# A change to a kernel

A Trainium2 kernel in raw Bass for eight cores. Each change is traced through the code before it is run; then its result is given, and at the end why.

## The inputs

From the reference program:

~~~python
kernel_name = 'mk_recurrent_d1_jaxref_2048_e7dc9e'
def setup_inputs(seed: int = 0):
    np.random.seed(seed)
    _w = jnp.asarray
    def _L0_attn_setup():
        import jax, jax.numpy as jnp
        import numpy as np
        import math
        DIM = 2048
        NUM_HEADS = 32
        HEAD_DIM = DIM // NUM_HEADS
        SEQ_LEN = 2048
        BATCH = 2
        ROPE_BASE = 10000.0
        def apply_rope(inputs, positions):
            head_dim = inputs.shape[-1]
            fraction = 2.0 * jnp.arange(head_dim // 2, dtype=inputs.dtype) / head_dim
            timescale = ROPE_BASE ** fraction
            sinusoid = positions[:, None] / timescale[None, None, :]
            sinusoid = sinusoid[..., None]
            sin = jnp.sin(sinusoid)
            cos = jnp.cos(sinusoid)
            first, second = jnp.split(inputs, 2, axis=-1)
            return jnp.concatenate([first * cos - second * sin, second * cos + first * sin], axis=-1)
        key = jax.random.key(seed)
        ks = jax.random.split(key, 9)
        s = 0.02
        inp = {'x': jax.random.normal(ks[0], (BATCH, SEQ_LEN, DIM), dtype=jnp.float32), 'wq_w': jax.random.normal(ks[1], (DIM, DIM), dtype=jnp.float32) * s, 'wq_b': jnp.zeros((DIM,), dtype=jnp.float32), 'wk_w': jax.random.normal(ks[2], (DIM, DIM), dtype=jnp.float32) * s, 'wk_b': jnp.zeros((DIM,), dtype=jnp.float32), 'wv_w': jax.random.normal(ks[3], (DIM, DIM), dtype=jnp.float32) * s, 'wv_b': jnp.zeros((DIM,), dtype=jnp.float32), 'wo_w': jax.random.normal(ks[4], (DIM, DIM), dtype=jnp.float32) * s, 'wo_b': jnp.zeros((DIM,), dtype=jnp.float32)}
        return inp
    _L0_attn_in = _L0_attn_setup()
    def _L0_ffn_setup():
        import jax, jax.numpy as jnp
        import numpy as np
        EPS = 1e-08
        def _quantize(w):
            gamma = jnp.mean(jnp.abs(w))
            return jnp.clip(jnp.round(w / (gamma + EPS)), -1.0, 1.0)
        def _bitlinear(x, w):
            return jnp.matmul(x, _quantize(w).T)
        key = jax.random.key(seed)
        k1, k2, k3, k4 = jax.random.split(key, 4)
        d, h = (2048, 5632)
        x = jax.random.normal(k1, (4, 2048, d), dtype=jnp.float32)
        w1 = jax.random.normal(k2, (h, d), dtype=jnp.float32)
        w2 = jax.random.normal(k3, (h, d), dtype=jnp.float32)
        w3 = jax.random.normal(k4, (d, h), dtype=jnp.float32)
        return {'x': x, 'w1': w1, 'w2': w2, 'w3': w3}
    _L0_ffn_in = _L0_ffn_setup()
    _d = {
        "L0_attn_x": _L0_attn_in["x"],
        "L0_attn_wq_w": _L0_attn_in["wq_w"],
        "L0_attn_wq_b": _L0_attn_in["wq_b"],
        "L0_attn_wk_w": _L0_attn_in["wk_w"],
        "L0_attn_wk_b": _L0_attn_in["wk_b"],
        "L0_attn_wv_w": _L0_attn_in["wv_w"],
        "L0_attn_wv_b": _L0_attn_in["wv_b"],
        "L0_attn_wo_w": _L0_attn_in["wo_w"],
        "L0_attn_wo_b": _L0_attn_in["wo_b"],
        "L0_ffn_w1": _L0_ffn_in["w1"],
        "L0_ffn_w2": _L0_ffn_in["w2"],
        "L0_ffn_w3": _L0_ffn_in["w3"],
    }
    _x0 = _d["L0_attn_x"]
    _d["L0_attn_x"] = jax.random.normal(jax.random.fold_in(jax.random.key(seed), 1), (8, 2048, 2048), dtype=_x0.dtype)
    del _x0
    return _d
~~~

## The kernel

This version passes the check below. Parts that the changes do not touch are left out, as marked.

~~~python
import contextlib
import numpy as np
import ml_dtypes
import concourse.bass as bass
import concourse.mybir as mybir
from concourse.bass_utils import run_bass_kernel_spmd
F32 = mybir.dt.float32
BF16 = mybir.dt.bfloat16
FP8 = mybir.dt.float8e4
AF = mybir.ActivationFunctionType
ALU = mybir.AluOpType
AX = mybir.AxisListType
L, D, H, NH = 2048, 2048, 5632, 32
LT, DT, HT, NP = L // 128, D // 128, H // 128, NH // 2
SPP = 20
NS = NP * SPP
NG = 2 * HT * 2
STEP = [(qb, kt0, kt0 == 0, kt0 + 2 == 4 * qb + 4) for qb in range(4) for kt0 in range(0, 4 * qb + 4, 2)]
BLOCK_END = {}
for _p in range(NP):
    for _i, _s in enumerate(STEP):
        if _s[3]:
            BLOCK_END[_p * SPP + _i] = 4 * _p + _s[0]
DIAG = [i for i in range(NS) if STEP[i % SPP][1] >= 4 * STEP[i % SPP][0]]
MASKS_TO = {s: n + 1 for n, s in enumerate(DIAG)}
RING, BANK, BEFORE = [], [], []
_last, _next = [-1, -1], 0
def _use(kind, p, a, bank):
    RING.append((kind, p, a))
    BANK.append(bank)
    BEFORE.append(-1)
    return len(RING) - 1
def _follow(r):
    BEFORE[r] = _last[BANK[r]]
    _last[BANK[r]] = r
def _item(kind, p, a, norm=None):
    global _next
    b, _next = _next, 1 - _next
    if norm is None:
        r = _use(kind, p, a, b)
        _follow(r)
        return [(r, 0, DT)]
    rn = _use(norm[0], norm[1], 0, 1 - b)
    r = _use(kind, p, a, b)
    _follow(r)
    _follow(rn)
    return [(r, 0, DT // 2), (rn, 0, 1), (r, DT // 2, DT)]
PRE = {}
for _lt in range(LT):
    PRE[_lt] = []
    if _lt >= 1 and _lt % 4 == 0:
        PRE[_lt] += _item("q", 0, _lt // 4 - 1) + _item("k", 0, _lt // 4 - 1)
    if 1 <= _lt <= 10:
        PRE[_lt] += _item("V", 0, _lt - 1)
PRE[LT - 1] += (_item("q", 0, 3) + _item("k", 0, 3) + _item("V", 0, 10, ("nq", 0)) + _item("V", 0, 11, ("nk", 0))
                + _item("V", 0, 12, ("b1", 0)) + _item("V", 0, 13, ("b2", 0)) + _item("V", 0, 14)
                + _item("V", 0, 15))
FILL = {s: [] for s in range(NS)}
ENDS = {s: [] for s in range(NS)}
for _p in range(NP - 1):
    _v = _p < 12
    _n, _g, _k = _p + 1, _p // 4 + 1, (_p % 4) * 4
    seq = [_item("q", _n, 0), _item("q", _n, 1), _item("q", _n, 2), _item("q", _n, 3), _item("k", _n, 0),
           _item("k", _n, 1, ("nq", _n)), _item("k", _n, 2), _item("k", _n, 3)]
    if _v:
        seq += [_item("V", _g, _k, ("nk", _n)), _item("V", _g, _k + 1, ("b1", _n)),
                _item("V", _g, _k + 2, ("b2", _n)), _item("V", _g, _k + 3)]
    _x = 0
    for _r, _a, _b in [piece for item in seq for piece in item]:
# ... lines 70 to 85 left out
def ends_of(pieces):
    return [r for r, a, b in pieces if b in (1, DT)]
NR = len(RING)
USE = {u: r for r, u in enumerate(RING)}
PIECE = {}
for _r, (_kind, _p, _a) in enumerate(RING):
    if _kind in "qk" and len(_kind) == 1:
        PIECE[_kind, _p, _a] = len(PIECE)
ROTS = {s: [] for s in range(NS + 4)}
for _s in range(NS):
    for _r in ENDS[_s]:
        if RING[_r][0] in ("q", "k"):
            ROTS[_s + 2].append(RING[_r])
GAM = {}
for _s in range(NS):
    if (_s // SPP) % 4 and _s % SPP not in (9, 13, 16, 17) and len(GAM) < NG:
        GAM[_s] = len(GAM)
assert len(GAM) == NG
EXTRA = {ht: [] for ht in range(HT)}
for _ht in range(21):
    EXTRA[_ht] = [("g3", j) for j in range(44 * _ht // 21, 44 * (_ht + 1) // 21)]
    EXTRA[_ht + 22] = [("w3", j) for j in range(44 * _ht // 21, 44 * (_ht + 1) // 21)]
STAGE = [("w1", 0), ("w2", 0)]
TILES_OF = {}
for _ht in range(HT):
    _n0 = len(STAGE)
    _e = EXTRA[_ht]
    if _ht + 1 < HT:
        STAGE += [("w1", _ht + 1)] + _e[:1] + [("w2", _ht + 1)] + _e[1:]
    TILES_OF[_ht] = list(range(_n0, len(STAGE)))
NQ_TO, NG3_TO = [], []
for _w, _j in STAGE:
    NQ_TO.append((NQ_TO[-1] if NQ_TO else 0) + (_w != "g3"))
    NG3_TO.append((NG3_TO[-1] if NG3_TO else 0) + (_w == "g3"))
STAGE_NO = {t: k for k, t in enumerate(STAGE)}
NSTAGE = len(STAGE)
def unit(it):
    return it + (it >= 88)
def build_nc():
    nc = bass.Bass("TRN2", target_bir_lowering=False, detect_race_conditions=False)
    def ext(name, sh, dt=F32):
        return nc.dram_tensor(name, sh, dt, kind="ExternalInput")
    def internal(name, sh, dt):
        return nc.dram_tensor(name, sh, dt, kind="Internal")
# ... lines 130 to 140 left out
    out_t = nc.dram_tensor("out", [L, D], F32, kind="ExternalOutput")
    ctx_d = internal("ctx_d", [NP * 128, L], BF16)
    sum_d = internal("sum_d", [2, 2048], F32)
# ... lines 144 to 147 left out
    def sem(name):
        return es.enter_context(nc.semaphore(name))
    def sems(name, n):
        return [sem(f"{name}{i}") for i in range(n)]
    def sb(name, sh, dt):
        return es.enter_context(nc.sbuf_tensor(name, sh, dt))
# ... lines 154 to 159 left out
    gacc = sb("gacc", [128, NG + HT], F32)
# ... lines 161 to 174 left out
    TOP = nc.sbuf_top
    BASE = TOP - 204800
    def at(name, sh, dt, off):
        return nc.alloc_sbuf_tensor_at(name, sh, dt, offset=BASE + off)
    nc.sbuf_top = BASE
    XNT = at("XNT", [128, DT * L], BF16, 0)
    VB = [at(f"VB{i}", [128, LT * 512], BF16, 65536 + i * 16384) for i in range(2)]
    WV = at("WV", [128, DT * 512], BF16, 98304)
    WQK = [at(f"WQK{i}", [128, 2 * DT * 128], BF16, 114688 + i * 8192) for i in range(2)]
    RAW = at("RAW", [128, 2 * L], BF16, 131072)
    SWP = at("SWP", [128, L], BF16, 139264)
    ROT0 = at("ROT0", [128, 2 * L], BF16, 143360)
    CTXO = [at(f"CTXO{i}", [128, 512], BF16, 151552 + i * 1024) for i in range(2)]
    ROT1 = at("ROT1", [128, 2 * L], BF16, 155648)
    ROT = [ROT0, ROT1]
    PB = [at(f"PB{i}", [128, 2048], BF16, 163840 + i * 4096) for i in range(2)]
    CTXS = [at(f"CTXS{i}", [128, 512], F32, o) for i, o in enumerate((172032, 174080, 153600))]
    SUMS = [at("SUMS0", [128, 512], F32, 176128), sums1]
    RB = at("RB", [128, 512], F32, 178176)
    GST = [at(f"GST{i}", [128, 1024], F32, 180224 + i * 4096) for i in range(2)]
    TAB = at("TAB", [128, 2 * L], BF16, 188416)
    SQ = [at(f"SQ{i}", [128, L], BF16, 196608 + i * 4096) for i in range(2)]
    XB = [at(f"XB{i}", [128, D], F32, o) for i, o in enumerate((81920, 90112, 155648, 163840, 180224))]
    XNB = [at(f"XNB{i}", [128, D], BF16, 172032 + i * 4096) for i in range(2)]
    LNJ = at("LNJ", [128, D], BF16, 151552)
    WO_PLACE = ([98304 + i * 4096 for i in range(4)] + [65536 + i * 4096 for i in range(4)]
                + [114688 + i * 4096 for i in range(4)] + [131072, 135168, 143360, 147456])
    WO = [at(f"WO{i}", [128, D], BF16, o) for i, o in enumerate(WO_PLACE)]
    BO = at("BO", [128, D], BF16, 139264)
    CTXL = [at(f"CTXL{i}", [128, NP * 256], BF16, o) for i, o in enumerate((188416, 81920, 90112))]
    SOUT = [at(f"SOUT{i}", [128, 1024], BF16, 196608 + i * 2048) for i in range(4)]
    W3R = at("W3R", [128, HT * D], FP8, 65536)
    WST = [at(f"WST{i}", [128, 2048], F32, 155648 + i * 8192) for i in range(3)]
    T8 = [at(f"T8_{i}", [128, 2 * DT * 128], FP8, 180224 + i * 4096) for i in range(2)]
    HIDS = [at(f"HIDS{i}", [128, 512], BF16, 188416 + i * 1024) for i in range(8)]
    SIG = [at(f"SIG{i}", [128, 512], BF16, 196608 + i * 1024) for i in range(4)]
    GJ = at("GJ", [128, 2048], BF16, 200704)
    HL = [at(f"HL{i}", [128, HT * 256], BF16, o) for i, o in enumerate((155648, 0, 22528))]
    XT = [at(f"XT{i}", [128, 1024], F32, 45056 + i * 4096) for i in range(4)]
    ST = [at(f"ST{i}", [128, 1024], BF16, 61440 + i * 2048) for i in range(2)]
    OT = [at(f"OT{i}", [128, 1024], F32, 180224 + i * 4096) for i in range(2)]
    GT = [at(f"GT{i}", [128, 1024], BF16, 196608 + i * 2048) for i in range(2)]
    def banks(group):
        with contextlib.ExitStack() as g:
            return [g.enter_context(nc.psum_tensor(n, sh, dt)) for n, sh, dt in group]
# ... lines 220 to 223 left out
    PSC, R = [psA, psB], [R0, R1]
    PP = banks([(f"PP{i}", [128, 1024], F32) for i in range(4)])
    POS = [PP[2], PP[0], PP[1]]
    l_cb, l_cf, l_bq, l_bv, l_bo, l_x = sem("l_cb"), sem("l_cf"), sem("l_bq"), sem("l_bv"), sem("l_bo"), sems("l_x", 5)
    l_wqk, l_wv, l_wo = sems("l_wqk", 2), sem("l_wv"), sem("l_wo")
    l_tab0, l_tab, l_swp, l_g = (sem("l_tab0"), sem("l_tab"), sems("l_swp", 4),
                                        sems("l_g", 2))
    l_ctx, l_st, l_hl, l_hlf = sems("l_ctx", 3), sems("l_st", 3), sems("l_hl", 3), sem("l_hlf")
    l_xt, l_s = sems("l_xt", 4), sems("l_s", 2)
    h_1, h_2, h_3, h_4 = sems("h_1", 2), sems("h_2", 2), sems("h_3", 2), sems("h_4", 2)
    s_ctx, s_s, s_hid, s_out = sems("s_ctx", 4), sems("s_s", 4), sems("s_hid", 8), sems("s_out", 2)
    p_tr, p_ring, p_s, p_pv, p_o, p_th = (sem("p_tr"), sem("p_ring"), sem("p_s"), sem("p_pv"), sem("p_o"),
                                          sem("p_th"))
    p_x1, p_up, p_dn = sem("p_x1"), sem("p_up"), sem("p_dn")
    a_st, a_sum, a_std, a_exp, a_sig, a_g3, a_g = (sem("a_st"), sem("a_sum"), sem("a_std"), sem("a_exp"),
                                                   sem("a_sig"), sem("a_g3"), sem("a_g"))
    v_init, v_nm, v_rs, v_xn, v_xnt = sem("v_init"), sem("v_nm"), sem("v_rs"), sem("v_xn"), sem("v_xnt")
    v_ring, v_sq, v_rm, v_rot, v_pr = sem("v_ring"), sem("v_sq"), sem("v_rm"), sem("v_rot"), sem("v_pr")
    v_mask, v_zero, v_cev, v_sev, v_ra, v_rcp, v_scl = (sem("v_mask"), sem("v_zero"), sem("v_cev"),
                                                        sem("v_sev"), sem("v_ra"), sem("v_rcp"), sem("v_scl"))
    v_gam, v_gs, v_th, v_oev, v_qg, v_q = (sem("v_gam"), sem("v_gs"), sem("v_th"), sem("v_oev"), sem("v_qg"),
                                           sem("v_q"))
    v_up, v_gm, v_out = sem("v_up"), sem("v_gm"), sem("v_out")
    o_rt = sem("o_rt")
    def rot_cols(m, lb):
        c = (m == "k") * L + lb * 512
        return slice(c, c + 512)
    def sync_program(e):
        def load_x(t):
            e.dma_start(out=XB[t % 5][:, :], in_=x_in.ap()[t * 128:(t + 1) * 128, :]).then_inc(l_x[t % 5], 16)
        def swaps(kind, p, lb):
            n = PIECE[kind, p, lb]
            e.wait_ge(v_ring, USE[kind, p, lb] + 1)
            if n >= 4:
                e.wait_ge(v_rot, n - 3)
            c = (n % 4) * 512
            for q in range(4):
                src = (q ^ 1) * 32
                e.dma_start(out=SWP[q * 32:q * 32 + 32, c:c + 512],
                            in_=RAW[src:src + 32, rot_cols(kind, lb)]).then_inc(l_swp[n % 4], 16)
        def load_tab(p):
            if p >= 1:
                e.wait_ge(v_rot, 8 * p)
            e.dma_start(out=TAB[:, :], in_=rope_in.ap()[p * 128:(p + 1) * 128, :]).then_inc(l_tab, 16)
        def block_steps(s):
            b = BLOCK_END.get(s - 3)
            if b is not None:
                e.wait_ge(v_sev, b + 1)
                e.dma_start(out=sum_d.ap()[b % 2:b % 2 + 1, :].rearrange("a (g c) -> (a g) c", g=4),
                            in_=bass.AP(SUMS[b % 2], 0, [[32 * 512, 4], [1, 512]])).then_inc(h_1[b % 2], 16)
            b = BLOCK_END.get(s - 4)
            if b is not None:
                e.wait_ge(h_1[b % 2], 16 * (b // 2 + 1))
                if b >= 2:
                    e.wait_ge(v_ra, b - 1)
                e.dma_start(out=bass.AP(rsm, (b % 2) * 16, [[32, 128], [4, 4], [1, 4]]),
                            in_=bass.AP(sum_d, (b % 2) * 2048, [[4, 128], [512, 4], [1, 4]])).then_inc(h_2[b % 2], 16)
            b = BLOCK_END.get(s - 7)
            if b is not None:
                e.wait_ge(v_rcp, b + 1)
                e.dma_start(out=bass.AP(rec_d, (b % 2) * 1024, [[4, 128], [512, 2], [1, 4]]),
                            in_=bass.AP(rec, (b % 2) * 8, [[16, 128], [4, 2], [1, 4]])).then_inc(h_3[b % 2], 16)
            b = BLOCK_END.get(s - 8)
            if b is not None:
                e.wait_ge(h_3[b % 2], 16 * (b // 2 + 1))
                if b >= 1:
                    e.wait_ge(v_scl, b)
                for h in range(2):
                    e.dma_start(out=RB[h * 64:h * 64 + 64, :],
                                in_=bass.AP(rec_d, (b % 2) * 1024 + h * 512, [[0, 64], [1, 512]])
                                ).then_inc(h_4[b % 2], 16)
            b = BLOCK_END.get(s - 11)
            if b is not None:
                e.wait_ge(v_scl, b + 1)
                p, qb = b // 4, b % 4
                e.dma_start(out=ctx_d.ap()[p * 128:(p + 1) * 128, qb * 512:(qb + 1) * 512],
                            in_=CTXO[b % 2][:, :]).then_inc(s_ctx[qb], 16)
        def load_ctx(c):
            e.wait_ge(s_ctx[c // 2], 16 * NP)
            if c == 0:
                e.wait_ge(v_rot, 8 * NP)
            elif c < 3:
                e.wait_ge(p_pv, NS)
            else:
                e.wait_ge(p_o, 4 * (c - 2))
            e.dma_start(out=bass.AP(CTXL[c % 3], 0, [[NP * 256, 128], [256, NP], [1, 256]]),
                        in_=bass.AP(ctx_d, c * 256, [[L, 128], [128 * L, NP], [1, 256]])).then_inc(l_ctx[c % 3], 16)
        def load_stage(k):
            if k >= 3:
                if STAGE[k - 3][0] == "g3":
                    e.wait_ge(a_g3, NG3_TO[k - 3])
                else:
                    e.wait_ge(v_q, NQ_TO[k - 3])
            what, j = STAGE[k]
            src = {"w1": w1_in, "w2": w2_in, "g3": w3_in, "w3": w3_in}[what]
            e.dma_start(out=WST[k % 3][:, :], in_=src.ap()[j * 128:(j + 1) * 128, :]).then_inc(l_st[k % 3], 16)
        for t in range(5):
            load_x(t)
        for lt in range(LT):
            if lt + 5 < LT:
                e.wait_ge(v_xn, lt + 1)
                load_x(lt + 5)
            if lt in (6, 10, 14):
# ... lines 327 to 331 left out
        for s in range(NS + 1):
# ... lines 333 to 336 left out
            if s % SPP == SPP - 1 and s // SPP + 2 < NP:
                load_tab(s // SPP + 2)
            if s == NS - 1:
                load_ctx(0)
        for k in range(32):
            if k >= 1:
                block_steps(NS + k)
            if k == 1:
                load_ctx(1)
                load_ctx(2)
            if k == 3:
                e.wait_ge(p_s, 2 * NS)
                load_stage(0)
                load_stage(1)
            if k == 9:
                e.wait_ge(v_scl, 4 * NP)
                load_stage(2)
            if k >= 4 and k % 4 == 0 and k // 4 + 2 < 8:
                load_ctx(k // 4 + 2)
        for k in range(3, NSTAGE):
            load_stage(k)
        def hid_stored(ht_end, lb):
            for b in (lb, lb + 4):
                last = max(i for i in range(lb, 4 * ht_end, 4) if i % 8 == b)
                e.wait_ge(s_hid[b], 16 * (last // 8 + 1))
        def load_hl(j, h0, h1, signal):
            e.dma_start(out=HL[j % 3][:, h0 * 256:h1 * 256],
                        in_=hid_d.ap()[j * 128:(j + 1) * 128, h0 * 256:h1 * 256]).then_inc(signal, 16)
# ... lines 365 to 389 left out
    def act_program(e):
# ... lines 391 to 393 left out
        def total(t):
            e.wait_ge(l_x[t % 5], 16 * (t // 5 + 1))
            if t >= 1:
                e.wait_ge(a_sum, t)
            if t >= 2:
                e.wait_ge(a_st, t - 1)
            e.activation(LNJ[:, :], XB[t % 5][:, :], AF.Copy, accum_out=st[:, 6 * t:6 * t + 1]).then_inc(a_sum, 1)
# ... lines 401 to 413 left out
        for s in range(NS):
            p = s // SPP
            qb, kt0, first, last = STEP[s % SPP]
            if s % SPP == 0:
                e.wait_ge(v_ring, USE["b2", p, 0] + 1)
            if s >= 2:
                e.wait_ge(p_pv, s - 1)
# ... lines 421 to 458 left out
    def pe_program(e):
        def ring_use(r, a, b):
            kind, p, n = RING[r]
            bank = R[BANK[r]]
            if a == 0:
                if BEFORE[r] >= 0:
                    e.wait_ge(v_ring, BEFORE[r] + 1)
                if kind == "q" and n == 0:
                    e.wait_ge(l_wqk[p % 2], 32 * (p // 2 + 1))
                if kind == "V" and n == 0:
                    e.wait_ge(l_wv, 32 * (p + 1))
            if kind in ("q", "k"):
# ... lines 471 to 475 left out
                if b == DT:
                    t.then_inc(p_ring, 1)
            elif kind == "V":
                for dt in range(a, b):
                    t = e.matmul(bank[:, :], XNT[:, dt * L + n * 128:dt * L + n * 128 + 128],
                                 WV[:, dt * 512:(dt + 1) * 512], start=(dt == 0), stop=(dt == DT - 1))
                if b == DT:
                    t.then_inc(p_ring, 1)
            elif kind in ("nq", "nk"):
                m = kind[1]
                e.wait_ge(v_sq, PIECE[m, p, 3] + 1)
                for lb in range(4):
                    t = e.matmul(bank[lb * 32:lb * 32 + 32, :], blk,
                                 SQ[m == "k"][:, lb * 512:(lb + 1) * 512], start=True, stop=True)
                t.then_inc(p_ring, 1)
            elif kind == "b1":
                e.wait_ge(l_cf, 16)
                e.wait_ge(v_ring, USE["nk", p, 0] + 1)
                for i in range(2):
                    t = e.matmul(bank[0:1, i * 128:(i + 1) * 128], nmx[:, i:i + 1], ident_f,
                                 start=True, stop=True)
                t.then_inc(p_ring, 1)
            else:
                e.wait_ge(o_rt, p + 1)
                e.matmul(bank[:, 0:2], ones_f[0:1, :], rt[:, :], start=True, stop=True).then_inc(p_ring, 1)
        def scores(s):
            p = s // SPP
            qb, kt0, first, last = STEP[s % SPP]
            rt_ = ROT[p % 2]
# ... lines 505 to 518 left out
        def context(s):
# ... lines 520 to 525 left out
            if first:
                if qb == 0:
                    e.wait_ge(v_zero, p + 1)
                    e.wait_ge(v_ring, USE["V", p // 4, 15] + 1)
                if s >= 1:
                    e.wait_ge(v_cev, 4 * p + qb)
# ... lines 532 to 551 left out
        for lt in range(LT):
            e.wait_ge(v_xn, lt + 1)
            for hf in range(2):
                if lt >= 2:
# ... lines 556 to 574 left out
        def out_item(n):
            lt, nh = n // 2, n % 2
            if n == 0:
                e.wait_ge(v_ring, NR)
                e.wait_ge(l_wo, 16 * 16)
            elif n < 3:
                e.wait_ge(a_exp, 2 * NS)
            else:
                e.wait_ge(v_oev, n - 2)
# ... lines 584 to 594 left out
        for n in range(1, 32):
            out_item(n)
            if n == 3:
                e.wait_ge(v_gs, 2)
                e.wait_ge(v_sev, 4 * NP)
                e.matmul(SM[:, 0:2], ones_f, gs[:, 0:2], start=True, stop=True).then_inc(p_th, 1)
        for it in range(4 * HT):
            ht, lb = it // 4, it % 4
            if it == 88:
                e.wait_ge(v_gs, 3)
                e.wait_ge(v_up, 88 - 3)
                e.matmul(PP[88 % 4][:, 0:1], ones_f, gs[:, 2:3], start=True, stop=True).then_inc(p_up, 1)
            u = unit(it)
            if it < 4:
# ... lines 609 to 612 left out
            for w in range(2):
                if lb == 0:
                    e.wait_ge(v_q, NQ_TO[STAGE_NO["w1" if w == 0 else "w2", ht]])
                for dt in range(DT):
                    c = w * 2048 + dt * 128
                    t = e.matmul(PP[u % 4][:, w * 512:(w + 1) * 512], T8[ht % 2][:, c:c + 128],
                                 XNT[:, dt * L + lb * 512:dt * L + lb * 512 + 512],
                                 start=(dt == 0), stop=(dt == DT - 1))
                t.then_inc(p_up if w else p_x1, 1)
        e.wait_ge(v_up, 4 * HT + 1)
        for n in range(32):
# ... lines 624 to 632 left out
            def product(h, q):
                o = h * D + nh * 1024 + q * 512
                return e.matmul(PP[n % 4][:, q * 512:(q + 1) * 512],
                                HL[j % 3][:, h * 256 + (lt % 2) * 128:h * 256 + (lt % 2) * 128 + 128],
                                W3R[:, o:o + 512], start=(h == 0), stop=(h == HT - 1))
# ... lines 638 to 647 left out
    def dve_program(e):
        e.memset(eps[:, :], 1e-5).then_inc(v_init, 1)
        e.memset(half[:, :], 0.5).then_inc(v_init, 1)
        def mean(t):
            c = 6 * t
            e.wait_ge(a_sum, t + 1)
            e.tensor_scalar(st[:, c + 1:c + 2], st[:, c:c + 1], -1.0 / D, None, ALU.mult).then_inc(v_nm, 1)
        def normalise(t):
            c = 6 * t
            e.wait_ge(a_std, t + 1)
            e.reciprocal(st[:, c + 4:c + 5], st[:, c + 3:c + 4]).then_inc(v_rs, 1)
            e.wait_ge(v_rs, 2 * t + 1)
            e.tensor_tensor(st[:, c + 5:c + 6], st[:, c + 1:c + 2], st[:, c + 4:c + 5], ALU.mult).then_inc(v_rs, 1)
            e.wait_ge(v_rs, 2 * t + 2)
            if t >= 2:
                e.wait_ge(p_tr, 2 * (t - 1))
            e.tensor_scalar(XNB[t % 2][:, :], XB[t % 5][:, :], st[:, c + 4:c + 5], st[:, c + 5:c + 6],
                            ALU.mult, ALU.add).then_inc(v_xn, 1)
        def turned(t):
            for hf in range(2):
                e.wait_ge(p_tr, 2 * t + hf + 1)
                dst = bass.AP(XNT, hf * 8 * L + t * 128, [[DT * L, 128], [L, 8], [1, 128]])
                src = bass.AP(pT[2 * (t % 2) + hf], 0, [[1024, 128], [128, 8], [1, 128]])
                e.tensor_copy(dst, src).then_inc(v_xnt, 1)
        def ring_out(r):
            kind, p, n = RING[r]
            bank = R[BANK[r]]
            e.wait_ge(p_ring, r + 1)
            if kind in ("q", "k"):
                b = (kind == "k") * NP + p
                if p == 0:
                    e.wait_ge(l_bq, 16)
                if p >= 1:
                    e.wait_ge(v_rot, PIECE[kind, p - 1, n] + 1)
                e.tensor_scalar(RAW[:, rot_cols(kind, n)], bank[:, :], bqk[:, b:b + 1], None, ALU.add
                                ).then_inc(v_ring, 1)
                e.wait_ge(v_ring, r + 1)
                e.tensor_tensor(SQ[kind == "k"][:, n * 512:(n + 1) * 512], RAW[:, rot_cols(kind, n)],
                                RAW[:, rot_cols(kind, n)], ALU.mult).then_inc(v_sq, 1)
            elif kind == "V":
                if n == 0:
                    e.wait_ge(l_bv, 16 * (p + 1))
                    if p == 1:
                        e.wait_ge(v_xn, LT)
                    if p >= 2:
                        e.wait_ge(p_pv, 4 * SPP * (p - 1))
                e.tensor_tensor(VB[p % 2][:, n * 512:(n + 1) * 512], bank[:, :], bv[p % 2][:, :],
                                ALU.add).then_inc(v_ring, 1)
            elif kind in ("nq", "nk"):
                i = int(kind == "nk")
                e.tensor_reduce(nmx[:, i:i + 1], bank[:, :], AX.X, ALU.max).then_inc(v_ring, 1)
            elif kind == "b1":
                e.tensor_reduce(mx[:, :], bass.AP(bank, 0, [[512, 1], [128, 2], [16, 2], [32, 4]]),
                                AX.X, ALU.max).then_inc(v_ring, 1)
                e.wait_ge(v_ring, r + 1)
                e.tensor_tensor(pr[:, :], mx[:, 0:2], mx[:, 2:4], ALU.mult).then_inc(v_pr, 1)
            else:
                if p >= 2:
                    e.wait_ge(a_exp, 2 * SPP * (p - 1))
                g = 2 * (p % 2)
                e.tensor_scalar(negm[:, g:g + 2], bank[:, 0:2], -0.125, None, ALU.mult).then_inc(v_ring, 1)
        def rotate(kind, p, lb):
            n = PIECE[kind, p, lb]
            c = (n % 4) * 512
            cols = rot_cols(kind, lb)
            if lb == 0 and p >= 2:
                e.wait_ge(p_s, 2 * SPP * (p - 1))
            if p == 0:
                e.wait_ge(l_tab0, 16)
            else:
                e.wait_ge(l_tab, 16 * p)
            e.wait_ge(l_swp[n % 4], 64 * (n // 4 + 1))
            e.tensor_tensor(ROT[p % 2][:, cols], RAW[:, cols], TAB[:, lb * 512:(lb + 1) * 512], ALU.mult
                            ).then_inc(v_rm, 1)
            e.tensor_tensor(SWP[:, c:c + 512], SWP[:, c:c + 512], TAB[:, L + lb * 512:L + (lb + 1) * 512],
                            ALU.mult).then_inc(v_rm, 1)
            e.wait_ge(v_rm, 2 * n + 2)
            e.tensor_tensor(ROT[p % 2][:, cols], ROT[p % 2][:, cols], SWP[:, c:c + 512], ALU.add
                            ).then_inc(v_rot, 1)
        def block_steps(s):
            b = BLOCK_END.get(s - 10)
            if b is not None:
                e.wait_ge(h_4[b % 2], 32 * (b // 2 + 1))
                if b >= 2:
                    q = b - 2
                    e.wait_ge(s_ctx[q % 4], 16 * (q // 4 + 1))
                e.tensor_tensor(CTXO[b % 2][:, :], CTXS[b % 3][:, :], RB[:, :], ALU.mult).then_inc(v_scl, 1)
            b = BLOCK_END.get(s - 2)
            if b is not None:
                e.wait_ge(p_pv, s - 1)
                if b >= 3:
                    e.wait_ge(v_scl, b - 2)
                e.tensor_copy(CTXS[b % 3][:, :], CX[:, :]).then_inc(v_cev, 1)
                if b >= 2:
                    e.wait_ge(h_1[b % 2], 16 * (b // 2))
                e.tensor_copy(SUMS[b % 2][:, :], SM[:, :]).then_inc(v_sev, 1)
            b = BLOCK_END.get(s - 6)
            if b is not None:
                e.wait_ge(h_2[b % 2], 16 * (b // 2 + 1))
                if b >= 2:
                    e.wait_ge(h_3[b % 2], 16 * (b // 2))
                o = (b % 2) * 8
                e.tensor_tensor(bass.AP(rec, o, [[16, 128], [4, 2], [1, 4]]),
                                bass.AP(rsm, 2 * o, [[32, 128], [8, 2], [1, 4]]),
                                bass.AP(rsm, 2 * o + 4, [[32, 128], [8, 2], [1, 4]]), ALU.add).then_inc(v_ra, 1)
                e.wait_ge(v_ra, b + 1)
                e.reciprocal(rec[:, o:o + 8], rec[:, o:o + 8]).then_inc(v_rcp, 1)
        def mask(s):
            qb, kt0, first, last = STEP[s % SPP]
            d0 = (kt0 - 4 * qb) * 128
            e.wait_ge(a_exp, 2 * s + 2)
            if qb == 0 and first:
                z = bass.AP(PB[s % 2], 512, [[2048, 128], [1024, 2], [1, 128]])
                e.memset(z, 0.0).then_inc(v_zero, 1)
            if s == 0:
                e.wait_ge(l_cb, 16)
            m = bass.AP(PB[s % 2], d0, [[2048, 128], [1024, 2], [640, 2], [1, 128]])
            tri = bass.AP(cb, tri_o, [[320, 128], [0, 2], [0, 2], [1, 128]])
            e.tensor_tensor(m, m, tri, ALU.mult).then_inc(v_mask, 1)
        def quantise(k):
            what, j = STAGE[k]
            n = NQ_TO[k]
            mi = {"w1": 0, "w2": 1, "w3": 2}[what]
            if what == "w3":
                dst = W3R[:, j * D:(j + 1) * D]
            else:
                dst = T8[j % 2][:, mi * 2048:(mi + 1) * 2048]
                if j >= 2:
                    e.wait_ge(p_up, unit(4 * (j - 2) + 3) + 1)
            e.wait_ge(l_st[k % 3], 16 * (k // 3 + 1))
            e.tensor_scalar(dst, WST[k % 3][:, :], th[:, mi:mi + 1], None, ALU.is_ge, saturate=False
                            ).then_inc(v_qg, 1)
            e.wait_ge(v_qg, n)
            e.scalar_tensor_tensor(dst, WST[k % 3][:, :], nth[:, mi:mi + 1], dst, ALU.is_le, ALU.subtract,
                                   saturate=False).then_inc(v_q, 1)
        def threshold(src, mi, w):
            e.tensor_scalar(th[:, mi:mi + w], src, 0.5 / (H * D), 0.5e-8, ALU.mult, ALU.add).then_inc(v_th, 1)
            e.wait_ge(v_th, 1 + 2 * (mi // 2))
            e.tensor_scalar(nth[:, mi:mi + w], th[:, mi:mi + w], -1.0, None, ALU.mult).then_inc(v_th, 1)
        mean(0)
        for t in range(LT):
            if t + 1 < LT:
                mean(t + 1)
            normalise(t)
            if t >= 1:
                turned(t - 1)
                for r in ends_of(PRE[t - 1]):
                    ring_out(r)
            if t in (7, 11, 15):
                rotate("q", 0, (t - 7) // 4)
                rotate("k", 0, (t - 7) // 4)
        turned(LT - 1)
        late = ends_of(PRE[LT - 1])
        for r in late[:4]:
            ring_out(r)
        rotate("q", 0, 3)
        ring_out(late[4])
        rotate("k", 0, 3)
        for r in late[5:]:
            ring_out(r)
        for s in range(NS):
# ... lines 809 to 811 left out
            if s in MASKS_TO:
                mask(s)
            for piece in ROTS[s]:
                rotate(*piece)
            if s in GAM:
                c = GAM[s]
                e.wait_ge(l_g[c % 2], 16 * (c // 2 + 1))
                e.tensor_reduce(gacc[:, c:c + 1], GST[c % 2][:, :], AX.X, ALU.add, apply_absolute_value=True
                                ).then_inc(v_gam, 1)
        e.wait_ge(l_bo, 16)
        for n in range(32):
            nh = n % 2
            block_steps(NS + n)
            e.wait_ge(p_o, n + 1)
            if n >= 4:
                e.wait_ge(s_s[n % 4], 16 * (n // 4))
            e.tensor_tensor(SOUT[n % 4][:, :], POS[n % 3][:, :], BO[:, nh * 1024:(nh + 1) * 1024], ALU.add
                            ).then_inc(v_oev, 1)
            if n == 2:
                e.wait_ge(v_gam, NG)
                for i in range(2):
                    e.tensor_reduce(gs[:, i:i + 1], gacc[:, i * 2 * HT:(i + 1) * 2 * HT], AX.X, ALU.add
                                    ).then_inc(v_gs, 1)
            if n == 5:
                e.wait_ge(p_th, 1)
                threshold(SM[:, 0:2], 0, 2)
                e.wait_ge(v_th, 2)
            if n in (10, 12):
                quantise((n - 10) // 2)
        for ht in range(HT):
            tiles = [k for k in TILES_OF[ht] if STAGE[k][0] != "g3"]
            for lb in range(4):
                it = 4 * ht + lb
                if it == 88:
                    e.wait_ge(p_up, 89)
# ... lines 847 to 849 left out
                u = unit(it)
                for k in tiles[lb:lb + 1] if lb < 3 else tiles[3:]:
                    if ht == 22 and lb == 0:
                        e.wait_ge(p_o, 32)
                    quantise(k)
# ... lines 855 to 860 left out
            if ht == 21:
                e.wait_ge(a_g3, HT)
                e.tensor_reduce(gs[:, 2:3], gacc[:, NG:NG + HT], AX.X, ALU.add).then_inc(v_gs, 1)
        for n in range(33):
            w = 1024 if n < 31 else 512
# ... lines 866 to 877 left out
    def pool_program(e):
        def load_wqk(p):
            for m in range(2):
                w = m * DT * 128
                e.dma_start(out=WQK[p % 2][:, w:w + DT * 128],
                            in_=wqk_in.ap()[p * 128:(p + 1) * 128, w:w + DT * 128]).then_inc(l_wqk[p % 2], 16)
        def load_wv(g):
            e.dma_start(out=bv[g % 2][:, :], in_=bass.AP(bv_in, g * 512, [[0, 128], [1, 512]])).then_inc(l_bv, 16)
            for hf in range(2):
                e.dma_start(out=WV[:, hf * 4096:(hf + 1) * 4096],
                            in_=wv_in.ap()[g * 128:(g + 1) * 128, hf * 4096:(hf + 1) * 4096]).then_inc(l_wv, 16)
        def load_wo(p):
            e.dma_start(out=WO[p][:, :], in_=wo_in.ap()[p * 128:(p + 1) * 128, :]).then_inc(l_wo, 16)
        def root(p):
            e.wait_ge(v_pr, p + 1)
            if p == 0:
                e.wait_ge(v_init, 2)
            else:
                e.wait_ge(p_ring, USE["b2", p - 1, 0] + 1)
            e.tensor_tensor(rt[:, :], pr[:, :], half[:, :], ALU.pow).then_inc(o_rt, 1)
        def load_g(c):
            if c >= 2:
                e.wait_ge(v_gam, c - 1)
            src = (w1_in, w2_in)[c // (2 * HT)]
            r = (c % (2 * HT)) // 2
            e.dma_start(out=GST[c % 2][:, :],
                        in_=src.ap()[r * 128:(r + 1) * 128, (c % 2) * 1024:(c % 2) * 1024 + 1024]
                        ).then_inc(l_g[c % 2], 16)
        load_wv(0)
        load_wqk(0)
        e.dma_start(out=TAB[:, :], in_=rope_in.ap()[0:128, :]).then_inc(l_tab0, 16)
        e.wait_ge(v_xn, 8)
        load_wqk(1)
        root(0)
        for s in range(NS):
            p = s // SPP
            if s % SPP == 0:
                if p + 2 < NP:
                    e.wait_ge(p_ring, USE["k", p, 3] + 1)
                    load_wqk(p + 2)
                if p % 4 == 0 and p // 4 + 1 < 4:
                    e.wait_ge(p_ring, USE["V", p // 4, 15] + 1)
                    load_wv(p // 4 + 1)
                if p == 12:
                    e.wait_ge(p_ring, USE["V", 3, 15] + 1)
                    for i in range(4):
                        load_wo(i)
                    e.wait_ge(p_pv, 12 * SPP)
                    for i in range(4, 8):
                        load_wo(i)
                if p == 15:
                    e.wait_ge(p_ring, NR)
                    for i in range(8, 12):
                        load_wo(i)
                    e.wait_ge(v_rot, 8 * NP)
                    e.wait_ge(p_s, 2 * 15 * SPP)
                    for i in range(12, 16):
                        load_wo(i)
                    e.dma_start(out=BO[:, :], in_=bass.AP(bo_in, 0, [[0, 128], [1, D]])).then_inc(l_bo, 16)
            if s == SPP - 4:
                e.wait_ge(p_tr, 2 * LT)
                load_g(0)
                load_g(1)
            for r in ENDS[s]:
                if RING[r][0] == "b1":
                    root(RING[r][1])
            if s in GAM and GAM[s] + 2 < NG:
                load_g(GAM[s] + 2)
        for it in range(4 * HT):
            ht, lb = it // 4, it % 4
            e.wait_ge(v_up, unit(it) + 1)
            e.dma_start(out=bass.AP(hid_d, 2 * lb * 128 * HT * 256 + ht * 256,
                                    [[HT * 256, 128], [128 * HT * 256, 2], [1, 256]]),
                        in_=bass.AP(HIDS[it % 8], 0, [[512, 128], [256, 2], [1, 256]])).then_inc(s_hid[it % 8], 16)
# ... lines 952 to 991 left out
    def f(a):
        return np.asarray(a, np.float32)
    def c(a, *sh):
        return np.ascontiguousarray(a).reshape(*sh)
# ... lines 996 to 1011 left out
def kernel(L0_attn_x, L0_attn_wq_w, L0_attn_wq_b, L0_attn_wk_w, L0_attn_wk_b,
           L0_attn_wv_w, L0_attn_wv_b, L0_attn_wo_w, L0_attn_wo_b,
           L0_ffn_w1, L0_ffn_w2, L0_ffn_w3):
    nc = build_nc()
    in_maps = make_in_maps(L0_attn_x, L0_attn_wq_w, L0_attn_wq_b, L0_attn_wk_w, L0_attn_wk_b,
                           L0_attn_wv_w, L0_attn_wv_b, L0_attn_wo_w, L0_attn_wo_b,
                           L0_ffn_w1, L0_ffn_w2, L0_ffn_w3, 8)
    res = run_bass_kernel_spmd(nc, in_maps, core_ids=list(range(8)))
    return np.stack([np.asarray(res.results[b]["out"], np.float32) for b in range(8)])
~~~

## The check

Each version is built for the chip and then run in the instruction-level simulator with its race detector on. The run must end, and the outputs must be finite and agree with the reference within bounds. A version can fail by a data race, a semaphore race, a deadlock, NaN or inf, wrong values, a read of memory that it has not written, or a refusal by the build. The simulator fills memory that was never written with NaN and refuses most reads of bytes that still belong to an earlier tile.

## Change 1, to the kernel above

~~~diff
--- before.py
+++ after.py
@@ -50,8 +50,8 @@
     PRE[_lt] = []
     if _lt >= 1 and _lt % 4 == 0:
         PRE[_lt] += _item("q", 0, _lt // 4 - 1) + _item("k", 0, _lt // 4 - 1)
-    if 1 <= _lt <= 10:
-        PRE[_lt] += _item("V", 0, _lt - 1)
+    if 5 <= _lt <= 14:
+        PRE[_lt] += _item("V", 0, _lt - 5)
 PRE[LT - 1] += (_item("q", 0, 3) + _item("k", 0, 3) + _item("V", 0, 10, ("nq", 0)) + _item("V", 0, 11, ("nk", 0))
                 + _item("V", 0, 12, ("b1", 0)) + _item("V", 0, 13, ("b2", 0)) + _item("V", 0, 14)
                 + _item("V", 0, 15))
@@ -97,9 +97,10 @@
         if RING[_r][0] in ("q", "k"):
             ROTS[_s + 2].append(RING[_r])
 GAM = {}
-for _s in range(NS):
-    if (_s // SPP) % 4 and _s % SPP not in (9, 13, 16, 17) and len(GAM) < NG:
-        GAM[_s] = len(GAM)
+for _p in range(NP):
+    _n = {0: 4, 4: 7, 8: 7, 12: 8, 15: 8}.get(_p, 13 if _p != 1 else 12)
+    for _k in range(_n):
+        GAM[_p * SPP + (_k * 20 + 10) // _n if _p else 16 + _k] = len(GAM)
 assert len(GAM) == NG
 EXTRA = {ht: [] for ht in range(HT)}
 for _ht in range(21):
@@ -191,7 +192,7 @@
     CTXS = [at(f"CTXS{i}", [128, 512], F32, o) for i, o in enumerate((172032, 174080, 153600))]
     SUMS = [at("SUMS0", [128, 512], F32, 176128), sums1]
     RB = at("RB", [128, 512], F32, 178176)
-    GST = [at(f"GST{i}", [128, 1024], F32, 180224 + i * 4096) for i in range(2)]
+    GST = [at(f"GST{i}", [128, 1024], F32, o) for i, o in enumerate((180224, 184320, 200704))]
     TAB = at("TAB", [128, 2 * L], BF16, 188416)
     SQ = [at(f"SQ{i}", [128, L], BF16, 196608 + i * 4096) for i in range(2)]
     XB = [at(f"XB{i}", [128, D], F32, o) for i, o in enumerate((81920, 90112, 155648, 163840, 180224))]
@@ -227,7 +228,7 @@
     l_cb, l_cf, l_bq, l_bv, l_bo, l_x = sem("l_cb"), sem("l_cf"), sem("l_bq"), sem("l_bv"), sem("l_bo"), sems("l_x", 5)
     l_wqk, l_wv, l_wo = sems("l_wqk", 2), sem("l_wv"), sem("l_wo")
     l_tab0, l_tab, l_swp, l_g = (sem("l_tab0"), sem("l_tab"), sems("l_swp", 4),
-                                        sems("l_g", 2))
+                                        sems("l_g", 3))
     l_ctx, l_st, l_hl, l_hlf = sems("l_ctx", 3), sems("l_st", 3), sems("l_hl", 3), sem("l_hlf")
     l_xt, l_s = sems("l_xt", 4), sems("l_s", 2)
     h_1, h_2, h_3, h_4 = sems("h_1", 2), sems("h_2", 2), sems("h_3", 2), sems("h_4", 2)
@@ -269,6 +270,8 @@
             b = BLOCK_END.get(s - 3)
             if b is not None:
                 e.wait_ge(v_sev, b + 1)
+                if b >= 2:
+                    e.wait_ge(h_2[b % 2], 16 * (b // 2))
                 e.dma_start(out=sum_d.ap()[b % 2:b % 2 + 1, :].rearrange("a (g c) -> (a g) c", g=4),
                             in_=bass.AP(SUMS[b % 2], 0, [[32 * 512, 4], [1, 512]])).then_inc(h_1[b % 2], 16)
             b = BLOCK_END.get(s - 4)
@@ -278,12 +281,14 @@
                     e.wait_ge(v_ra, b - 1)
                 e.dma_start(out=bass.AP(rsm, (b % 2) * 16, [[32, 128], [4, 4], [1, 4]]),
                             in_=bass.AP(sum_d, (b % 2) * 2048, [[4, 128], [512, 4], [1, 4]])).then_inc(h_2[b % 2], 16)
-            b = BLOCK_END.get(s - 7)
+            b = BLOCK_END.get(s - 9)
             if b is not None:
                 e.wait_ge(v_rcp, b + 1)
+                if b >= 2:
+                    e.wait_ge(h_4[b % 2], 32 * (b // 2))
                 e.dma_start(out=bass.AP(rec_d, (b % 2) * 1024, [[4, 128], [512, 2], [1, 4]]),
                             in_=bass.AP(rec, (b % 2) * 8, [[16, 128], [4, 2], [1, 4]])).then_inc(h_3[b % 2], 16)
-            b = BLOCK_END.get(s - 8)
+            b = BLOCK_END.get(s - 10)
             if b is not None:
                 e.wait_ge(h_3[b % 2], 16 * (b // 2 + 1))
                 if b >= 1:
@@ -292,7 +297,7 @@
                     e.dma_start(out=RB[h * 64:h * 64 + 64, :],
                                 in_=bass.AP(rec_d, (b % 2) * 1024 + h * 512, [[0, 64], [1, 512]])
                                 ).then_inc(h_4[b % 2], 16)
-            b = BLOCK_END.get(s - 11)
+            b = BLOCK_END.get(s - 14)
             if b is not None:
                 e.wait_ge(v_scl, b + 1)
                 p, qb = b // 4, b % 4
@@ -348,7 +353,7 @@
                 e.wait_ge(p_s, 2 * NS)
                 load_stage(0)
                 load_stage(1)
-            if k == 9:
+            if k == 17:
                 e.wait_ge(v_scl, 4 * NP)
                 load_stage(2)
             if k >= 4 and k % 4 == 0 and k // 4 + 2 < 8:
@@ -484,9 +489,10 @@
             elif kind in ("nq", "nk"):
                 m = kind[1]
                 e.wait_ge(v_sq, PIECE[m, p, 3] + 1)
+                sq = SQ[m == "k" and p == 0]
                 for lb in range(4):
                     t = e.matmul(bank[lb * 32:lb * 32 + 32, :], blk,
-                                 SQ[m == "k"][:, lb * 512:(lb + 1) * 512], start=True, stop=True)
+                                 sq[:, lb * 512:(lb + 1) * 512], start=True, stop=True)
                 t.then_inc(p_ring, 1)
             elif kind == "b1":
                 e.wait_ge(l_cf, 16)
@@ -669,6 +675,11 @@
                 dst = bass.AP(XNT, hf * 8 * L + t * 128, [[DT * L, 128], [L, 8], [1, 128]])
                 src = bass.AP(pT[2 * (t % 2) + hf], 0, [[1024, 128], [128, 8], [1, 128]])
                 e.tensor_copy(dst, src).then_inc(v_xnt, 1)
+        def square(kind, p, n):
+            e.wait_ge(v_ring, USE[kind, p, n] + 1)
+            sq = SQ[kind == "k" and p == 0]
+            e.tensor_tensor(sq[:, n * 512:(n + 1) * 512], RAW[:, rot_cols(kind, n)],
+                            RAW[:, rot_cols(kind, n)], ALU.mult).then_inc(v_sq, 1)
         def ring_out(r):
             kind, p, n = RING[r]
             bank = R[BANK[r]]
@@ -681,9 +692,8 @@
                     e.wait_ge(v_rot, PIECE[kind, p - 1, n] + 1)
                 e.tensor_scalar(RAW[:, rot_cols(kind, n)], bank[:, :], bqk[:, b:b + 1], None, ALU.add
                                 ).then_inc(v_ring, 1)
-                e.wait_ge(v_ring, r + 1)
-                e.tensor_tensor(SQ[kind == "k"][:, n * 512:(n + 1) * 512], RAW[:, rot_cols(kind, n)],
-                                RAW[:, rot_cols(kind, n)], ALU.mult).then_inc(v_sq, 1)
+                if p == 0 or (kind, n) != ("k", 0):
+                    square(kind, p, n)
             elif kind == "V":
                 if n == 0:
                     e.wait_ge(l_bv, 16 * (p + 1))
@@ -696,6 +706,8 @@
             elif kind in ("nq", "nk"):
                 i = int(kind == "nk")
                 e.tensor_reduce(nmx[:, i:i + 1], bank[:, :], AX.X, ALU.max).then_inc(v_ring, 1)
+                if kind == "nq" and p >= 1:
+                    square("k", p, 0)
             elif kind == "b1":
                 e.tensor_reduce(mx[:, :], bass.AP(bank, 0, [[512, 1], [128, 2], [16, 2], [32, 4]]),
                                 AX.X, ALU.max).then_inc(v_ring, 1)
@@ -725,7 +737,7 @@
             e.tensor_tensor(ROT[p % 2][:, cols], ROT[p % 2][:, cols], SWP[:, c:c + 512], ALU.add
                             ).then_inc(v_rot, 1)
         def block_steps(s):
-            b = BLOCK_END.get(s - 10)
+            b = BLOCK_END.get(s - 13)
             if b is not None:
                 e.wait_ge(h_4[b % 2], 32 * (b // 2 + 1))
                 if b >= 2:
@@ -741,7 +753,7 @@
                 if b >= 2:
                     e.wait_ge(h_1[b % 2], 16 * (b // 2))
                 e.tensor_copy(SUMS[b % 2][:, :], SM[:, :]).then_inc(v_sev, 1)
-            b = BLOCK_END.get(s - 6)
+            b = BLOCK_END.get(s - 8)
             if b is not None:
                 e.wait_ge(h_2[b % 2], 16 * (b // 2 + 1))
                 if b >= 2:
@@ -793,9 +805,9 @@
                 turned(t - 1)
                 for r in ends_of(PRE[t - 1]):
                     ring_out(r)
-            if t in (7, 11, 15):
-                rotate("q", 0, (t - 7) // 4)
-                rotate("k", 0, (t - 7) // 4)
+            if t in (11, 13, 15):
+                rotate("q", 0, (t - 11) // 2)
+                rotate("k", 0, (t - 11) // 2)
         turned(LT - 1)
         late = ends_of(PRE[LT - 1])
         for r in late[:4]:
@@ -815,8 +827,8 @@
                 rotate(*piece)
             if s in GAM:
                 c = GAM[s]
-                e.wait_ge(l_g[c % 2], 16 * (c // 2 + 1))
-                e.tensor_reduce(gacc[:, c:c + 1], GST[c % 2][:, :], AX.X, ALU.add, apply_absolute_value=True
+                e.wait_ge(l_g[c % 3], 16 * (c // 3 + 1))
+                e.tensor_reduce(gacc[:, c:c + 1], GST[c % 3][:, :], AX.X, ALU.add, apply_absolute_value=True
                                 ).then_inc(v_gam, 1)
         e.wait_ge(l_bo, 16)
         for n in range(32):
@@ -836,8 +848,8 @@
                 e.wait_ge(p_th, 1)
                 threshold(SM[:, 0:2], 0, 2)
                 e.wait_ge(v_th, 2)
-            if n in (10, 12):
-                quantise((n - 10) // 2)
+            if n in (16, 18):
+                quantise((n - 16) // 2)
         for ht in range(HT):
             tiles = [k for k in TILES_OF[ht] if STAGE[k][0] != "g3"]
             for lb in range(4):
@@ -896,17 +908,19 @@
                 e.wait_ge(p_ring, USE["b2", p - 1, 0] + 1)
             e.tensor_tensor(rt[:, :], pr[:, :], half[:, :], ALU.pow).then_inc(o_rt, 1)
         def load_g(c):
-            if c >= 2:
-                e.wait_ge(v_gam, c - 1)
+            if c >= 3:
+                e.wait_ge(v_gam, c - 2)
             src = (w1_in, w2_in)[c // (2 * HT)]
             r = (c % (2 * HT)) // 2
-            e.dma_start(out=GST[c % 2][:, :],
+            e.dma_start(out=GST[c % 3][:, :],
                         in_=src.ap()[r * 128:(r + 1) * 128, (c % 2) * 1024:(c % 2) * 1024 + 1024]
-                        ).then_inc(l_g[c % 2], 16)
+                        ).then_inc(l_g[c % 3], 16)
+        load_wqk(0)
+        e.wait_ge(v_xn, 1)
         load_wv(0)
-        load_wqk(0)
+        e.wait_ge(v_xn, 6)
         e.dma_start(out=TAB[:, :], in_=rope_in.ap()[0:128, :]).then_inc(l_tab0, 16)
-        e.wait_ge(v_xn, 8)
+        e.wait_ge(v_xn, 12)
         load_wqk(1)
         root(0)
         for s in range(NS):
@@ -934,15 +948,16 @@
                     for i in range(12, 16):
                         load_wo(i)
                     e.dma_start(out=BO[:, :], in_=bass.AP(bo_in, 0, [[0, 128], [1, D]])).then_inc(l_bo, 16)
-            if s == SPP - 4:
+            if s == 2:
                 e.wait_ge(p_tr, 2 * LT)
-                load_g(0)
-                load_g(1)
+                e.wait_ge(p_ring, USE["nk", 0, 0] + 1)
+                for c in range(3):
+                    load_g(c)
             for r in ENDS[s]:
                 if RING[r][0] == "b1":
                     root(RING[r][1])
-            if s in GAM and GAM[s] + 2 < NG:
-                load_g(GAM[s] + 2)
+            if s in GAM and GAM[s] + 3 < NG:
+                load_g(GAM[s] + 3)
         for it in range(4 * HT):
             ht, lb = it // 4, it % 4
             e.wait_ge(v_up, unit(it) + 1)
~~~

### Trace

1. The hunks in order:
 - `PRE`: group-0 V items 0..9 move from lt 1..10 to lt 5..14.
 - `GAM`: new placement of the 176 gamma reductions.
 - `GST`: third slot at 200704, with `l_g` now 3 semaphores.
 - Sync `block_steps`: two new waits (`h_2`, `h_4`); offsets 7, 8, 11 become 9, 10, 14. `load_stage(2)` moves from k 9 to 17.
 - PE `nq`/`nk` and DVE `square`: for p >= 1 both q and k squares use `SQ[0]`, and k block 0's square moves behind the `nq` reduction.
 - DVE `block_steps`: 10 becomes 13, 6 becomes 8. Rotates of pair 0 move to t 11, 13, 15. `GST` is indexed by 3; `quantise` moves to n 16, 18.
 - Pool: `load_g` by 3, start-up waits reordered, first loads at s == 2.

2. `PRE`. lt 5 gives V0 and lt 14 gives V9; the lt 15 list still begins q3, k3, nq, V10, nk, so `late[:4]` and `late[4]` keep their meaning. V n needs XNT tile n, now five tiles back rather than one. `USE`, `BANK` and `BEFORE` are regenerated by `_item`.

3. `GAM` count. Pairs 0, 1, 4, 8, 12, 15 give 4+12+7+7+8+8 = 46; ten others give 130; total 176 = 2*44*2. With n at most 13, `(_k*20+10)//_n` is strictly increasing. Pair 0 uses 16..19. Pair 15 uses offsets 1,3,6,8,11,13,16,18, so c = 173 is at s 313 and c = 175 at 318. The assert holds.

4. `GST[2]` covers 200704..204799, exactly `SQ[1]`, and also `SOUT[2..3]` and `GJ`. Question: can the first load hit `SQ[1]` in use? Pool waits `p_ring >= USE["nk",0,0]+1`, so PE has read the last `SQ[1]` data; later pairs use `SQ[0]`. `GST[0..1]` lie on `XB[4]`, whose last reader feeds transposes covered by `p_tr >= 32`. Both are ordered.

5. At the other end, DVE writes `SOUT[2]` at n 2, before `wait_ge(v_gam, NG)`. The last slot-2 read is c = 173 at s 313, on DVE itself. At s 319 block 62 (end 311, plus 8) issues the `v_ra` add and then waits `v_ra >= 63`; that later DVE completion follows c = 173 and 175 on the same queue. `GJ` comes with the first g3 tile, stage 3, which waits `v_q >= 1`. Ordered.

6. `load_g(c)` waits `v_gam >= c-2`, meaning reduction c-3 finished, which is the slot's previous tenant. DVE waits `16*(c//3+1)` on `l_g[c%3]`, and the next load on that semaphore follows the reduction after that wait, so no two increments compete. Stalls of Pool: at s 240 it waits `p_pv >= 240`, while three tiles (steps 241, 243, 246) were already issued. At s 300 it waits for `v_rot` 128; tiles for 301, 303, 306 were issued. Neither starves DVE on the printed lines.

7. Single `SQ[0]`. Ring order is q0,q1,q2,q3,k0,nq,k1,k2,k3. q squares raise `v_sq` to 8p+4, which is what `nq` awaits. `ring_out(nq)` waits `p_ring`, so PE has read the q squares; only then does `square("k",p,0)` write `SQ[0]`. k1 follows, since the `nq` piece ends before k1's second half. `nk` awaits 8p+8, reached after k3. The next pair's q0 square comes after `ring_out(nk)`. RAW k0 is not rewritten before then, because rotation only reads RAW. For p = 0, k uses `SQ[1]` on both engines, through the same expression.

8. Does moving the start-up deadlock? Pool: `load_wqk(0)`, `v_xn` 1, `load_wv(0)`, `v_xn` 6, TAB, `v_xn` 12. V0 is at lt 5; rotation at t 11 needs `l_tab0`, issued after t 5. The swap pieces 4, 5 need `v_rot` 1, 2, met at t 11; pieces 6, 7 need 3, 4, met at t 13. The sync lines holding those swaps are left out; `if lt in (6, 10, 14):` is printed. Rotation order is unchanged. TAB (188416..196607) does not overlap any `XB`.

9. Block chain; ends within a pair are 1, 5, 11, 19. Per block E: DVE copy at E+2, sums store at +3, reload +4, DVE add +8, rec store +9, RB load +10, scale +13, context store +14. The new `h_2` wait, for b-2, concerns a DMA at E(b-2)+4; two blocks are at least 6 steps apart, so it was issued earlier. The same holds for `h_4`: E(b-2)+10 precedes E(b)+9. Both wait values equal the maximum reached then, so neither is ambiguous.

10. The tight case is RB load of b = 4p: sync step 20p+11 waits `v_scl` from block 4p-1, scaled at DVE step 20p+12. That scale needs `h_4` from sync 20p+9 and a context store of block 4p-3 (end 20p-15) at sync 20p-1. Correction to the earlier-step concern: DVE also finishes step 20p+11 first, whose rotates use pieces ended at 20p+9. Their swaps are in omitted sync lines; with the printed `range(NS + 1)` nothing shows them later than sync 20p+10. No printed cycle appears.

11. CTXS, three slots: copy of b = 4p+2 at 20p+13 waits the scale of 4p-1 at 20p+12, earlier on the same queue; other gaps are wider. Scale of b waits `s_ctx` of b-2, at E(b-2)+14 <= E(b)+8. The add waits `h_3` of b-2, at +9. All issued earlier.

12. Tail. Block 63 (E 319): add at n 7, rec store k 8, RB load k 9, scale n 12, store k 13. `load_ctx(4)` at k 8 needs `p_o` 8 and block 62's store at k 5; `load_ctx(5)` at k 12 needs `p_o` 12, whose items use contexts 0..2. `load_ctx(6)` at k 16 needs block 63's store, issued at k 13. DVE n 12 needs only `h_4` from k 9. `load_stage(2)` at k 17 waits `v_scl` 64, which covers CTXS, RB and the SUMS store. `quantise(0)` at n 16 reads `WST[0]` loaded at k 3 and thresholds from n 5.

13. Forecast. The riskiest new access is the `GST[2]` load over `SQ[1]`, closed by `e.wait_ge(p_ring, USE["nk", 0, 0] + 1)`; the riskiest wait is step 10's, which closes with one step of slack. No fault was found, so a pass is expected, with the omitted swap lines as the remaining doubt.

Verdict before the run: it passes the check (chance of passing: 88 in 100).

### Result

The version passed the check. It also gave the right result on a Trainium2 chip.

## Why change 1 passed

A near version failed with a data race:

~~~text
RaceCondition: Single-core race (core 0)
WRITE(sum_d) without proper synchronization with prior op READ(sum_d) that updates h_21 to 480, but this WRITE only waited on h_21 >= 464. Both are SDMA packets (numbered per (queue, engine) ring, over the whole run, in the order their producers registered them): prior is packets on HWDGE queue of SP (qSPDynamicHW) engines 0,1,2,3,4,5,6,7,8,9,10,11,12,13,14,15 (#897 on engine 0); current is packets on HWDGE queue of SP (qSPDynamicHW) engines 0,1,2,3 (#901 on engine 0): the two DMAs spray these bytes over their engines differently (or the simulator does not know which engine moves which byte of [cut]
[cut]
~~~

From that version to this one:

~~~diff
--- before.py
+++ after.py
@@ -271,4 +271,6 @@
             if b is not None:
                 e.wait_ge(v_sev, b + 1)
+                if b >= 2:
+                    e.wait_ge(h_2[b % 2], 16 * (b // 2))
                 e.dma_start(out=sum_d.ap()[b % 2:b % 2 + 1, :].rearrange("a (g c) -> (a g) c", g=4),
                             in_=bass.AP(SUMS[b % 2], 0, [[32 * 512, 4], [1, 512]])).then_inc(h_1[b % 2], 16)
@@ -283,4 +285,6 @@
             if b is not None:
                 e.wait_ge(v_rcp, b + 1)
+                if b >= 2:
+                    e.wait_ge(h_4[b % 2], 32 * (b // 2))
                 e.dma_start(out=bass.AP(rec_d, (b % 2) * 1024, [[4, 128], [512, 2], [1, 4]]),
                             in_=bass.AP(rec, (b % 2) * 8, [[16, 128], [4, 2], [1, 4]])).then_inc(h_3[b % 2], 16)
~~~

The place that could most easily have broken is the reuse of `sum_d`. Block b's store overwrites the row that block b-2's reload reads.

In the kernel before the change, DVE added block b-2 at E(b-2)+6, after waiting on `h_2`, and copied SUMS for b at E(b)+2. The smallest gap between E(b-2) and E(b) is 6, so that copy came at E(b-2)+8 or later. `e.wait_ge(v_sev, b + 1)` therefore implied that the reload was done.

Moving the add to +8 puts both in one DVE step for b = 4p+1, and in `block_steps` the copy stands before the add. The implication through that add's `h_2` wait is lost.

The message fits block 61. Its copy is at 305+2 = 307, block 59's add at 299+8 = 307. Block 59's reload raises `h_2[1]` to 480, while the write was covered only to 464. The added `e.wait_ge(h_2[b % 2], 16 * (b // 2))` supplies 480.

The rule, from the Trainium skill's DMA page and the message: two DMAs on one issuing queue that spread over their engines differently, here 16 engines against 4, are not ordered by that queue; a wait for the full semaphore count orders them.

The `h_4` wait looks redundant: `v_rcp` for b comes at E(b-2)+14 or later, after the scale at +13 that waited on `h_4` (dropping it alone: not run).

The trace in hindsight. In step 12, "needs only `h_4`" is too narrow: by the printed lines DVE at n 12 also waits on `s_ctx[1]` (block 61's store, issued at sync step 319), on `p_o` 13 and on `s_s[0]`. The trace closed the other moves by count, but the deciding wait got only half its test: step 9 proved it cannot block and that its value is unambiguous, and never asked what it guards. Neither step 9 nor step 13 saw that the add's move from +6 to +8 removed the old cover of `sum_d`. Steps 8 and 10 rested on left-out sync lines for the swaps; the pass settles that these cause no deadlock in the simulator, and the chip run also ended with the right result. Step 7's order of `nk` before the next pair also leans on left-out lines for pairs whose filling has no V items.

To carry over. When a consumer step is delayed in a software pipeline, recheck each DRAM buffer whose reuse was ordered only through that consumer's wait, at the smallest block gap and in program order within the step. A DMA issued later on the same queue supplies that order by itself, with no wait, only for a write after a read, and only where the same engine moves the same bytes in both.
